# A change to a kernel

A Trainium2 kernel in raw Bass. Each change is traced through the code before it is run; then its result is given, and at the end why.

## The inputs

From the reference program:

~~~python
kernel_name = 'mk_conv_preact_d4_conv_nchw384_r4_a704d7'
~~~

The reference program's inputs, by name, type and shape:

~~~text
x: float32 [16, 96, 16, 16]
L0_conv_qkv_w: float32 [288, 96]
L0_conv_qkv_b: float32 [288]
L0_conv_proj_w: float32 [96, 96]
L0_conv_proj_b: float32 [96]
L0_conv_rpb_table: float32 [225, 12]
L0_conv_rel_index: int32 [64, 64]
L1_conv_w_qkv: float32 [96, 1152]
L1_conv_w_out: float32 [384, 96]
L1_conv_b_out: float32 [96]
L1_conv_pos_emb: float32 [15, 15]
L2_conv_w_dw: float32 [96, 1, 3, 3]
L2_conv_w_pw: float32 [96, 96, 1, 1]
L3_conv_q_w: float32 [96, 96]
L3_conv_q_gamma: float32 [96]
L3_conv_q_beta: float32 [96]
L3_conv_q_mean: float32 [96]
L3_conv_q_var: float32 [96]
L3_conv_k_w: float32 [96, 96]
L3_conv_k_gamma: float32 [96]
L3_conv_k_beta: float32 [96]
L3_conv_k_mean: float32 [96]
L3_conv_k_var: float32 [96]
L3_conv_v_w: float32 [96, 96]
L3_conv_v_gamma: float32 [96]
L3_conv_v_beta: float32 [96]
L3_conv_v_mean: float32 [96]
L3_conv_v_var: float32 [96]
L3_conv_p_w: float32 [96, 96]
L3_conv_p_gamma: float32 [96]
L3_conv_p_beta: float32 [96]
L3_conv_p_mean: float32 [96]
L3_conv_p_var: float32 [96]
~~~

## The kernel

This version passes the check below. Parts that the changes do not touch are left out, as marked.

~~~python
from contextlib import ExitStack
import numpy as np
import concourse.bass as bass
from concourse import mybir
F32 = mybir.dt.float32
BF16 = mybir.dt.bfloat16
I32 = mybir.dt.int32
ALU = mybir.AluOpType
ACT = mybir.ActivationFunctionType
AX = mybir.AxisListType
B, C, SIDE = 16, 96, 16
T = SIDE * SIDE
WIN, WT, NW = 8, 64, 4
HEADS, NP, NU, NH = 12, 3, 2, 2
GROUP = 3
EPS = 1e-5
NEG = -1e30
# ... lines 18 to 24 stand in the diff
INNER = HEADS * HD1
CONSTS = {}
# ... lines 27 to 31 left out
N_CONST = _at
# ... lines 33 to 54 left out
        src = (tok // WIN + w // 2 * 4) % WIN * WIN + (tok % WIN + w % 2 * 4) % WIN
# ... lines 56 to 66 left out
        self.v_uses = 2 if self.wide else 1
# ... lines 68 to 77 left out
        self.v_ready = sem(f"l{n}_v_ready")
# ... lines 79 to 93 left out
        self.y_ready = sem(f"l{n}_y_ready")
        self.residual = sem(f"l{n}_residual")
def build(nc, a, out):
    ctx = ExitStack()
    with ctx:
        ctx.enter_context(nc.allow_non_contiguous_dma(reason="small weights and tables, loaded once"))
        def sb(name, shape, dt=F32):
            return ctx.enter_context(nc.sbuf_tensor(name, shape, dt))
        def sem(name):
            return ctx.enter_context(nc.semaphore(name))
        bank = [ctx.enter_context(nc.psum_tensor(f"bank{i}", [128, 512], F32)) for i in range(8)]
# ... lines 105 to 108 left out
        ps_mix = bank[7]
        x = sb("x", [C, B * T])
        cst = sb("cst", [128, N_CONST])
        def const(name, rows=128):
            lo, hi = CONSTS[name]
            return cst[0:rows, lo:hi]
        ident = const("ident")
        ones = const("ones")
        w0_raw = sb("w0_raw", [C, 3, C])
        w0T = sb("w0T", [128, 2 * 128 + C])
# ... lines 119 to 122 left out
        p0T = sb("p0T", [128, C])
        p0_b = sb("p0_b", [C, 1])
        rel_bc = sb("rel_bc", [REL_LO, WT * WT], I32)
# ... lines 126 to 130 left out
        w1 = sb("w1", [128, 3 * INNER])
        p1 = sb("p1", [128, NP, C])
        p1_b = sb("p1_b", [C, 1])
        pos = sb("pos", [WT, WT])
        bias1 = sb("bias1", [128, NW, WT])
        dw = sb("dw", [C, 9])
        dw_u = sb("dw_u", [C, 9])
        pw_raw = sb("pw_raw", [C, C])
        pw_u = sb("pw_u", [C, C])
        pw_abs = sb("pw_abs", [C, 1])
        pwT = sb("pwT", [C, C])
        tapT = sb("tapT", [C, PE_TAPS, C])
        q_mean = sb("q_mean", [C, 4])
        w3_raw = sb("w3_raw", [C, 4, C])
        w3_rest = sb("w3_rest", [C, 2, 4 * C])
        w3_parts = sb("w3_parts", [128, 3, 4 * C], BF16)
        bn = sb("bn", [C, 4, 4])
        bn_r = sb("bn_r", [C, 4])
# ... lines 149 to 166 stand in the diff
        k0 = [sb(f"k0_{i}", [128, NU, T + WT]) for i in range(2)]
        v0 = [sb(f"v0_{i}", [128, NW * NP, NH, NH * NU * HD0]) for i in range(2)]
        q1 = [sb(f"q1_{i}", [128, 3, NW, 2, WT]) for i in range(2)]
        k1 = [sb(f"k1_{i}", [128, NU, NP, T + WT]) for i in range(2)]
        v1 = [sb(f"v1_{i}", [128, NW * NP, NH, NU * HD1]) for i in range(2)]
# ... lines 172 to 176 left out
        heads0 = [sb(f"heads0_{i}", [128, T]) for i in range(2)]
        heads1 = [sb(f"heads1_{i}", [128, NP, T]) for i in range(2)]
        y_attn = sb("y_attn", [C, T])
        pad = [sb(f"pad{i}", [C, SIDE + 2, 2, SIDE + 2]) for i in range(2)]
        conv = [sb(f"conv{i}", [C, 2 * SIDE, SIDE]) for i in range(2)]
        xn3 = sb("xn3", [C, 2 * T])
        spike_in = sb("spike_in", [128, 2 * T], BF16)
# ... lines 184 to 191 left out
        kv_parts = sb("kv_parts", [C, 2, 2, C], BF16)
        spike_a = sb("spike_a", [128, 2 * T], BF16)
# ... lines 194 to 212 stand in the diff
        def x_of(s, n=1):
            return x[:, bass.ds(s * T, n * T)]
# ... lines 215 to 218 left out
        def window_pieces(L, w):
# ... lines 220 to 229 left out
            if not wy:
                return [(lambda i: cols(i[:, half:half + WIN]), tok)]
            return [(lambda i, k=k: cols(i[:, k * 3 * half:(k * 3 + 1) * half]),
# ... lines 233 to 257 stand in the diff
                    at_ = u * 64 + p * NH * HD0
                    yield b0_qk[at_:at_ + NH * HD0, :], bias_qk[u, p % NP]
            for k in range(2):
                yield b0_v[:, k * C:(k + 1) * C], a["L0_conv_qkv_b"][2 * C:3 * C].unsqueeze(0).broadcast_to([128, C])
            for h in range(NH):
                for u in range(NU):
# ... lines 264 to 269 stand in the diff
                    yield (p1[(h * NU + u) * HD1:(h * NU + u + 1) * HD1, :, :],
                           a["L1_conv_w_out"].rearrange("(p u h d) c -> h u d p c", p=NP, u=NU, h=NH)[h, u])
            yield p1_b[:, :], a["L1_conv_b_out"].unsqueeze(1)
            yield dw[:, :], a["L2_conv_w_dw"].rearrange("c a y x -> c (a y x)")
            yield pw_raw[:, :], a["L2_conv_w_pw"].rearrange("o i y x -> o (i y x)")
            for j, name in enumerate("qkvp"):
# ... lines 276 to 289 stand in the diff
                count[0] += 1
                ins.then_inc(dve_prep, 1)
                dve.wait_ge(dve_prep, count[0])
            dve.wait_ge(w_in, W_IN)
            for t, n in ((0, REL_LO), (1, REL - REL_LO)):
                step(nc.vector.tensor_copy(table_parts[0:n, t, 0, :], table[0:n, t, :]))
                step(nc.vector.tensor_tensor(table_rest[0:n, 0, t, :], table[0:n, t, :], table_parts[0:n, t, 0, :], ALU.subtract))
# ... lines 297 to 330 stand in the diff
                for h in range(NH):
                    src = bank[2 + k0_ // BIAS_KEYS][0:WT, 0:n * 3 * HEADS] \
                        .rearrange("q (k part g h) -> q h g k part", k=n, part=3, h=NH)[:, h]
                    step(nc.vector.tensor_reduce(bias0[h * WT:(h + 1) * WT, :, k0_:k0_ + n], src, AX.X, ALU.add))
# ... lines 335 to 391 stand in the diff
                last = nc.tensor.transpose(bank[0][0:C, t * C:(t + 1) * C], w0_raw[:, t, :], ident[0:C, 0:C])
            last.then_inc(pe_prep, 1)
            nc.tensor.transpose(bank[1][0:C, 0:C], p0_raw[:, :], ident[0:C, 0:C]).then_inc(pe_prep, 1)
            pe.wait_ge(dve_prep, done["onehot"])
            for k in range(WT):
                for t, n in ((0, REL_LO), (1, REL - REL_LO)):
                    sel = onehot[0:n, t, :].rearrange("r (q k) -> r q k", k=WT)[:, :, k]
                    last = nc.tensor.matmul(
# ... lines 400 to 406 stand in the diff
                        def block44(ap, i, j):
                            return ap.rearrange("q (yb y xb x) -> q yb y xb x", yb=2, xb=2, y=4)[:, i, :, j, :]
                        last = nc.tensor.matmul(block44(ps_mix[:, w * WT:(w + 1) * WT], yb, xb),
# ... lines 410 to 460 stand in the diff
                        ("v", 0, "dve", 4), ("v", 1, "act", 4)]
# ... lines 462 to 493 left out
        def win_count(s, w):
            return s * NW + (w + 1)
# ... lines 496 to 524 left out
        def pe_scores(pe, L, s, w, half):
            if half == 0:
                if w == 0:
                    for i in range(L.qk_uses):
                        evacuated(pe, L, s, i)
                wait(pe, L.s.biased, win_count(s, w - 2))
            par = parity(s)
            keys = slice(w * WT, (w + 2) * WT)
            for g in range(half * NP, (half + 1) * NP):
                p, u = g // NU, g % NU
                if L.wide:
                    q, k = q1[par][:, p, w, :, :], k1[par][:, u, p, keys]
                else:
                    q, k = q0[par][:, w, p * NH:(p + 1) * NH, :], k0[par][:, u, keys]
                last = nc.tensor.matmul(ps_scores[w % 2][:, g * WT:(g + 2) * WT], q, k, start=True, stop=True)
            if half:
                last.then_inc(L.s.scores_ready, 1)
# ... lines 542 to 547 left out
        def pe_values(pe, L, s, w):
# ... lines 549 to 559 left out
            else:
# ... lines 561 to 564 left out
                for p in range(NP):
                    for h in range(NH):
                        last = nc.tensor.matmul(ps_heads[p * 32:(p + 1) * 32, w * WT:(w + 1) * WT],
# ... lines 568 to 570 left out
            last.then_inc(L.s.pv_done, 1)
# ... lines 572 to 577 stand in the diff
                    last = nc.tensor.matmul(o, p1[:, p, :], heads1[parity(s)][:, p, :], start=(p == 0), stop=(p == NP - 1))
            else:
                last = nc.tensor.matmul(o, p0T[:, :], heads0[parity(s)][:, :], start=True, stop=True)
            last.then_inc(L.s.out_ready, 1)
# ... lines 582 to 588 left out
        def act_heads(act, L, s, w):
            act.wait_ge(L.s.pv_done, win_count(s, w))
            if L.wide:
                nc.scalar.copy(heads1[parity(s)][:, :, w * WT:(w + 1) * WT],
                               ps_heads[:, 0:NP * WT].rearrange("r (p q) -> r p q", p=NP)).then_inc(L.s.heads_sb, 1)
            else:
                nc.scalar.copy(heads0[parity(s)][0:C, :], ps_heads[0:C, 0:T]).then_inc(L.s.heads_sb, 1)
        def act_out(act, L, s):
            act.wait_ge(L.s.out_ready, s + 1)
            wait(act, L.s.residual, s * L.adds)
            nc.scalar.activation(y_attn[:, :], ps_mix[0:C, 0:T], ACT.Identity,
                                 bias=(p1_b if L.wide else p0_b)[:, 0:1]).then_inc(L.s.y_ready, 1)
# ... lines 601 to 640 left out
        def evacuate(eng, who, L, s, i, first=0, end=99):
# ... lines 642 to 660 left out
        def evacuate_step(eng, who, L, s, w, nxt, nxt2):
            for ahead, i, first, end in L.evacs_at[w]:
                if nxt2 if ahead == 2 else nxt:
                    evacuate(eng, who, L, moved(s, ahead), i, first, end)
# ... lines 665 to 670 stand in the diff
                b = bias0[:, :, :]
            nc.vector.tensor_tensor(probs[w][:, :, :], ps_scores[w % 2][:, 0:NP * NU * WT].rearrange("p (g k) -> p g k", k=WT),
                                    b, ALU.add).then_inc(L.s.biased, 1)
            dve.wait_ge(L.s.biased, win_count(s, w))
            nc.vector.tensor_reduce(row_max[w][:, :], probs[w][:, :, :], AX.X, ALU.max).then_inc(L.s.maxed, 1)
        def dve_sum(dve, L, s, w):
            dve.wait_ge(L.s.exped, win_count(s, w))
            nc.vector.tensor_reduce(row_sum[w][:, :], probs[w][:, :, :], AX.X, ALU.add).then_inc(L.s.summed, 1)
            dve.wait_ge(L.s.summed, win_count(s, w))
            nc.vector.reciprocal(inv_sum[w][:, :], row_sum[w][:, :]).then_inc(L.s.inverted, 1)
        def dve_new_x(dve, L, s):
# ... lines 682 to 687 stand in the diff
                    tokens = xn[parity(s)][0:C, w, :].rearrange("c (y x) -> c y x", x=WIN)
                    nc.vector.tensor_scalar(of_tokens(tokens), of_image(image(x_of(s))), gn_mean[:, bass.ds(s * 1, 1)],
                                            gn_rstd[:, bass.ds(s * 1, 1)], ALU.subtract, ALU.mult).then_inc(L.s.xn_ready, 1)
# ... lines 691 to 696 left out
        def pool_scale(pool, L, s, w):
            pool.wait_ge(L.s.inverted, win_count(s, w))
            nc.gpsimd.tensor_tensor(probs[w][:, :, :], probs[w][:, :, :], by_row(inv_sum[w]),
                                    ALU.mult).then_inc(L.s.scaled, 1)
        def pool_residual(pool, L, s, half):
            parts = [(w, *part) for w in range(NW) for part in window_pieces(L, w)]
            n = len(parts) // 2
# ... lines 704 to 710 stand in the diff
        def at(s, w):
# ... lines 712 to 751 left out
        def pool_sample(pool, L, s, prev, nxt, nxt2):
            for w in range(NW):
                if w < 2 or nxt:
                    pool_shift(pool, L, *at(s, w + 2))
                if w < 3 or nxt:
# ... lines 757 to 807 stand in the diff
            dve_norm(dve, L, 1)
# ... lines 809 to 843 stand in the diff
            rows = pad[par][:, :, :, :].rearrange("c y b x -> c (y b) x")
# ... lines 845 to 873 left out
        def act_l2(act, j, par, nxt, nxt2):
            if nxt2:
                act.wait_ge(l2_pw, j + 1)
                act_pad(act, j + 2, par)
# ... lines 878 to 887 left out
        stored = [sem(f"l3_stored{i}") for i in range(2)]
        ATTN_SCALE = float(np.float32(12 ** -0.5 * 2)) / 64
        def act_l3_norm(act, j, par):
# ... lines 891 to 897 stand in the diff
            dve.wait_ge(l3["norm"], j * 2 + 2)
            nc.vector.tensor_scalar(rounded[:, :], xn3[:, :], 4.0, ROUND, ALU.min, ALU.add).then_inc(l3["spike_a0"], 1)
            dve.wait_ge(l3["spike_a0"], j + 1)
            wait(dve, l3["qkv"], j * 3)
            nc.vector.tensor_scalar(spike_in[0:C, :], rounded[:, :], ROUND, None, ALU.subtract).then_inc(l3["spike"], 1)
# ... lines 903 to 908 stand in the diff
                                            start=(part == 0), stop=(part == 2))
                last.then_inc(l3["qkv"], 1)
# ... lines 911 to 947 left out
            def step(ins):
                n[0] += 1
                ins.then_inc(l3["kv_step"], 1)
                dve.wait_ge(l3["kv_step"], j * 4 + n[0])
# ... lines 952 to 975 left out
            nc.vector.tensor_scalar(spike_a[0:C, :], rounded_a[:, :], ROUND, None, ALU.subtract).then_inc(l3["spike_a"], 1)
# ... lines 977 to 983 left out
        def act_l3_proj(act, j, par):
            act.wait_ge(l3["proj"], j + 1)
            wait(act, l3["out"], j)
            nc.scalar.activation(y3[:, :], bank[6][0:C, :], ACT.Identity, bias=bn_b[:, 3:4],
                                 scale=bn_s4[:, 3:4]).then_inc(l3["y"], 1)
# ... lines 989 to 995 stand in the diff
            sp.dma_start(out[bass.ds(j * 2, 2)].rearrange("b c h w -> c b (h w)"),
                         y_out[par][:, :].rearrange("c (b t) -> c b t", b=2)).then_inc(stored[par], 16)
        def pe_l3(pe, j, par, nxt, nxt2):
# ... lines 999 to 1005 left out
        def act_l3(act, j, par, nxt, nxt2):
            if nxt2:
                act_l3_norm(act, j + 2, par)
            act_l3_attn(act, j, par)
            if nxt:
                act_l3_turn(act, j + 1, 1 - par)
            if nxt2:
                act_l3_relu(act, j + 2, par)
            act_l3_proj(act, j, par)
# ... lines 1015 to 1022 left out
        def pool_l3(pool, j, par, nxt, nxt2):
# ... lines 1024 to 1093 stand in the diff
    import concourse.bacc as bacc
    from concourse.bass_utils import run_bass_kernel_spmd
# ... lines 1096 to 1106 left out
~~~

## The check

Each version is built for the chip and then run in the instruction-level simulator with its race detector on. The run must end, and the outputs must be finite and agree with the reference within bounds. A version can fail by a data race, a semaphore race, a deadlock, NaN or inf, wrong values, a read of memory that it has not written, or a refusal by the build. The simulator fills memory that was never written with NaN and refuses most reads of bytes that still belong to an earlier tile.

## Change 1, to the kernel above

~~~diff
--- before.py
+++ after.py
@@ -18,7 +18,7 @@
 ROUND = 12582912.0
 REL = (2 * WIN - 1) ** 2
 WARM = 8
-PE_TAPS = 5
+PE_TAPS = 4
 BIAS_KEYS = 13
 REL_LO = 113
 HD0, HD1 = C // HEADS, 32
@@ -149,18 +149,19 @@
         bn_s = sb("bn_s", [C, 4])
         bn_s4 = sb("bn_s4", [C, 4])
         bn_t = sb("bn_t", [C, 4])
+        bn_m = sb("bn_m", [C, 4])
         bn_b = sb("bn_b", [C, 4])
         ident_b = sb("ident_b", [C, C], BF16)
         stats = sb("stats", [C, 6 * B])
-        gn_sq = sb("gn_sq", [C, 2 * B])
-        gn_sum = sb("gn_sum", [C, 2 * B])
+        gn_sq = sb("gn_sq", [C, B])
+        gn_sum = sb("gn_sum", [C, B])
         gn_shift = sb("gn_shift", [C, B])
-        gn_in = sb("gn_in", [C, 2 * B])
-        gn_m2 = sb("gn_m2", [C, B])
-        gn_var = sb("gn_var", [C, B])
+        gn_in = sb("gn_in", [C, B])
+        gn_m2 = sb("gn_m2", [C, B // 2])
+        gn_var = sb("gn_var", [C, B // 2])
         gn_negmean = sb("gn_negmean", [C, B])
         gn_mean = sb("gn_mean", [C, B])
-        gn_veps = sb("gn_veps", [C, B])
+        gn_veps = sb("gn_veps", [C, B // 2])
         gn_rstd = sb("gn_rstd", [C, B])
         xn = [sb(f"xn{i}", [128, NW, WT]) for i in range(2)]
         q0 = [sb(f"q0_{i}", [128, NW, NP * NH, WT]) for i in range(2)]
@@ -194,19 +195,22 @@
         y3 = sb("y3", [C, 2 * T])
         y_out = [sb(f"y_out{i}", [C, 2 * T]) for i in range(2)]
         x_in = sem("x_in")
+        rel_in = sem("rel_in")
+        pos_in = sem("pos_in")
         w_in = sem("w_in")
-        bias_in = sem("bias_in")
+        late_in = sem("late_in")
+        zeroed = sem("zeroed")
         dve_prep = sem("dve_prep")
         pe_prep = sem("pe_prep")
         pool_prep = sem("pool_prep")
         stat = sem("stat")
+        gn_step = sem("gn_step")
         gn_pe = sem("gn_pe")
         gn_eps = sem("gn_eps")
         gn_done = sem("gn_done")
         L0, L1 = Attention(0, HD0), Attention(1, HD1)
         L0.s, L1.s = AttentionSems(sem, 0), AttentionSems(sem, 1)
         N_X = 4
-        BIAS_IN = 16 * (1 + WIN)
         def wait(eng, s, v):
             if not (isinstance(v, int) and v <= 0):
                 eng.wait_ge(s, v)
@@ -233,25 +237,24 @@
                      lambda t, k=k: tok(t[:, k * half:(k + 1) * half])) for k in range(2)]
         marks = {}
         block = ctx.enter_context(nc.Block())
-        loads = []
         @block.sync
         def _(sp):
+            sp.dma_start(rel_bc[:, :], a["L0_conv_rel_index"].rearrange("q k -> (q k)").unsqueeze(0)
+                         .broadcast_to([REL_LO, WT * WT])).then_inc(rel_in, 16)
             n = B // N_X
             for i in range(N_X):
                 sp.dma_start(x[:, i * n * T:(i + 1) * n * T].rearrange("c (b t) -> c b t", t=T),
                              a["x"][i * n:(i + 1) * n].rearrange("b c h w -> c b (h w)")).then_inc(x_in, 16)
-            sp.dma_start(rel_bc[:, :], a["L0_conv_rel_index"].rearrange("q k -> (q k)").unsqueeze(0)
-                         .broadcast_to([REL_LO, WT * WT])).then_inc(bias_in, 16)
             flipped = a["L1_conv_pos_emb"]
             for i in range(WIN):
                 src = bass.AP(tensor=flipped.tensor, offset=flipped.offset + i * (2 * WIN - 1),
                               ap=[[1, WIN], [2 * WIN - 1, WIN], [1, WIN]])
-                sp.dma_start(pos[i * WIN:(i + 1) * WIN, :].rearrange("q (y x) -> q y x", x=WIN), src).then_inc(bias_in, 16)
-        def weight_loads():
+                sp.dma_start(pos[i * WIN:(i + 1) * WIN, :].rearrange("q (y x) -> q y x", x=WIN), src).then_inc(pos_in, 16)
+        def first_loads():
             yield cst[:, :], a["consts"]
-            yield w0_raw[:, :, :], a["L0_conv_qkv_w"].rearrange("(t o) i -> o t i", o=C)
             yield table[:, 0, :], a["L0_conv_rpb_table"][0:REL_LO]
             yield table[0:REL - REL_LO, 1, :], a["L0_conv_rpb_table"][REL_LO:REL]
+            yield w0_raw[:, :, :], a["L0_conv_qkv_w"].rearrange("(t o) i -> o t i", o=C)
             bias_qk = a["L0_conv_qkv_b"].rearrange("(t p u e) -> u p e t", t=3, p=NP, u=NU)[:, :, :, 0:2]
             for u in range(NU):
                 for p in range(NP + 1):
@@ -264,6 +267,7 @@
                     yield (p0_raw[:, :].rearrange("o (p h u d) -> o h u p d", p=NP, h=NH, u=NU)[:, h, u],
                            a["L0_conv_proj_w"].rearrange("o (p u h d) -> o h u p d", p=NP, h=NH, u=NU)[:, h, u])
             yield p0_b[:, :], a["L0_conv_proj_b"].unsqueeze(1)
+        def late_loads():
             yield w1[0:C, :], a["L1_conv_w_qkv"]
             for h in range(NH):
                 for u in range(NU):
@@ -276,14 +280,31 @@
                 yield w3_raw[:, j, :], a[f"L3_conv_{name}_w"]
                 for i, what in enumerate(("gamma", "beta", "mean", "var")):
                     yield bn[:, i, j:j + 1], a[f"L3_conv_{name}_{what}"].unsqueeze(1)
-        loads = list(weight_loads())
-        W_IN = 16 * len(loads)
+        W_IN, LATE_IN = (16 * len(list(each())) for each in (first_loads, late_loads))
         @block.scalar
         def _(act):
-            for dst, src in loads:
+            for dst, src in first_loads():
                 act.dma_start(dst, src).then_inc(w_in, 16)
-        PE_W0, PE_P0, PE_BIAS, PE_POS, PE_PW_SUM, PE_PW, PE_W3 = range(1, 8)
+            for dst, src in late_loads():
+                act.dma_start(dst, src).then_inc(late_in, 16)
+        PE_W0, PE_P0, PE_BIAS, PE_POS, PE_W3, PE_PW_SUM, PE_PW = range(1, 8)
         done = {}
+        zero_buffers = [w0T[:, :], p0T[C:, :], *(t[C:, :, :] for t in xn), *(t[C:, :] for t in heads0),
+                        *(t[:, :, :] for t in k0),
+                        *(t[:, :, :, :] for t in v0), *(t[:, :, :, :] for t in v1),
+                        *(t[:, :, :, :] for t in k1), w1[C:, :],
+                        w3_parts[C:, :, :], spike_in[C:, :], spike_a[C:, :],
+                        *(t[:, :, :, :] for t in pad)]
+        def pool_prepare(pool):
+            for i, t in enumerate(zero_buffers):
+                nc.gpsimd.memset(t, 0.0).then_inc(zeroed, 1)
+                pool.wait_ge(zeroed, i + 1)
+            pool.wait_ge(w_in, W_IN)
+            pool.wait_ge(late_in, LATE_IN)
+            nc.gpsimd.tensor_scalar(bn_t[:, :], bn[:, 3, :], EPS, None, ALU.add).then_inc(pool_prep, 1)
+            pool.wait_ge(pool_prep, 1)
+            nc.gpsimd.tensor_tensor(bn_r[:, :], bn_t[:, :], const("minus_half", C).broadcast_to([C, 4]),
+                                    ALU.pow).then_inc(pool_prep, 1)
         def dve_prepare(dve):
             count = [0]
             def step(ins):
@@ -297,34 +318,61 @@
                 step(nc.vector.tensor_copy(table_parts[0:n, t, 1, :], table_rest[0:n, 0, t, :]))
                 step(nc.vector.tensor_tensor(table_rest[0:n, 1, t, :], table_rest[0:n, 0, t, :], table_parts[0:n, t, 1, :], ALU.subtract))
                 step(nc.vector.tensor_copy(table_parts[0:n, t, 2, :], table_rest[0:n, 1, t, :]))
-            dve.wait_ge(bias_in, BIAS_IN)
+            dve.wait_ge(rel_in, 16)
             lo = CONSTS["rows"][0]
             for t in range(2):
                 step(nc.vector.tensor_scalar(onehot[:, t, :], rel_bc[:, :], cst[0:REL_LO, lo + t:lo + t + 1], None,
                                              ALU.is_equal))
             done["onehot"] = count[0]
-            for v in v0 + v1:
-                step(nc.vector.memset(v[:, :, :, :], 0.0))
+            dve.wait_ge(x_in, 16 * N_X)
+            with dve.Fori(0, B) as s:
+                dve_stats(dve, 0, s)
+            dve.wait_ge(zeroed, len(zero_buffers))
             dve.wait_ge(pe_prep, PE_W0)
-            step(nc.vector.memset(w0T[:, :], 0.0))
             for u in range(NU):
                 step(nc.vector.tensor_copy(
                     w0T[0:C, 0:256].rearrange("c (t u r) -> c u t r", t=2, u=NU)[:, u, :, 0:48].rearrange("c t (p e) -> c t p e", p=NP),
                     bank[0][0:C, 0:2 * C].rearrange("c (t p u e) -> c u t p e", t=2, p=NP, u=NU)[:, u]))
             step(nc.vector.tensor_copy(w0T[0:C, 256:], bank[0][0:C, 2 * C:3 * C]))
-            for t in (w1[C:, :], p0T[C:, :]):
-                step(nc.vector.memset(t, 0.0))
-            for t in xn:
-                step(nc.vector.memset(t[C:, :, :], 0.0))
-            for t in heads0:
-                step(nc.vector.memset(t[C:, :], 0.0))
-            for k in k0:
-                step(nc.vector.memset(k[:, :, :], 0.0))
-            for k in k1:
-                step(nc.vector.memset(k[:, :, :, :], 0.0))
             dve.wait_ge(pe_prep, PE_P0)
             step(nc.vector.tensor_copy(p0T[0:C, :], bank[1][0:C, 0:C]))
             step(nc.vector.tensor_scalar(b0_q[:, :], const("qmask0"), b0_qk[:, 0:1], None, ALU.mult))
+            dve.wait_ge(late_in, LATE_IN)
+            step(nc.vector.tensor_reduce(pw_abs[:, :], pw_raw[:, :], AX.X, ALU.add, apply_absolute_value=True))
+            done["pw_abs"] = count[0]
+            step(nc.vector.tensor_reduce(q_mean[:, 0:1], dw[:, :], AX.X, ALU.add, apply_absolute_value=True))
+            step(nc.vector.tensor_scalar(q_mean[:, 0:1], q_mean[:, 0:1], 1.0 / 9, 1e-5, ALU.mult, ALU.max))
+            step(nc.vector.reciprocal(q_mean[:, 1:2], q_mean[:, 0:1]))
+            step(nc.vector.tensor_scalar(dw_u[:, :], dw[:, :], q_mean[:, 1:2], ROUND, ALU.mult, ALU.add))
+            step(nc.vector.tensor_scalar(dw_u[:, :], dw_u[:, :], ROUND, 1.0, ALU.subtract, ALU.min))
+            step(nc.vector.tensor_scalar(dw_u[:, :], dw_u[:, :], -1.0, None, ALU.max))
+            step(nc.vector.tensor_tensor(dw_u[:, :], dw_u[:, :], dw[:, :], ALU.subtract))
+            step(nc.vector.tensor_tensor(dw_u[:, :], dw_u[:, :], dw[:, :], ALU.add))
+            step(nc.vector.tensor_scalar(dw_u[:, :], dw_u[:, :], q_mean[:, 0:1], None, ALU.mult))
+            dve.wait_ge(pool_prep, 2)
+            step(nc.vector.tensor_tensor(bn_s[:, :], bn_r[:, :], bn[:, 0, :], ALU.mult))
+            step(nc.vector.tensor_scalar(bn_s4[:, :], bn_s[:, :], 0.25, None, ALU.mult))
+            step(nc.vector.tensor_tensor(bn_m[:, :], bn_s[:, :], bn[:, 2, :], ALU.mult))
+            step(nc.vector.tensor_tensor(bn_b[:, :], bn[:, 1, :], bn_m[:, :], ALU.subtract))
+            step(nc.vector.tensor_copy(ident_b[:, :], cst[0:C, 0:C]))
+            dve_group_norm(dve, 0, 0)
+            dve.wait_ge(pe_prep, PE_W3)
+            w3 = bank[1][0:C, C:5 * C]
+            step(nc.vector.tensor_copy(w3_parts[0:C, 0, :], w3))
+            step(nc.vector.tensor_tensor(w3_rest[:, 0, :], w3, w3_parts[0:C, 0, :], ALU.subtract))
+            step(nc.vector.tensor_copy(w3_parts[0:C, 1, :], w3_rest[:, 0, :]))
+            step(nc.vector.tensor_tensor(w3_rest[:, 1, :], w3_rest[:, 0, :], w3_parts[0:C, 1, :], ALU.subtract))
+            step(nc.vector.tensor_copy(w3_parts[0:C, 2, :], w3_rest[:, 1, :]))
+            dve.wait_ge(pe_prep, PE_PW_SUM)
+            step(nc.vector.tensor_scalar(q_mean[:, 2:3], bank[0][0:C, 0:1], 1.0 / (C * C), 1e-5, ALU.mult, ALU.max))
+            step(nc.vector.reciprocal(q_mean[:, 3:4], q_mean[:, 2:3]))
+            step(nc.vector.tensor_scalar(pw_u[:, :], pw_raw[:, :], q_mean[:, 3:4], ROUND, ALU.mult, ALU.add))
+            step(nc.vector.tensor_scalar(pw_u[:, :], pw_u[:, :], ROUND, 1.0, ALU.subtract, ALU.min))
+            step(nc.vector.tensor_scalar(pw_u[:, :], pw_u[:, :], -1.0, None, ALU.max))
+            step(nc.vector.tensor_tensor(pw_u[:, :], pw_u[:, :], pw_raw[:, :], ALU.subtract))
+            step(nc.vector.tensor_tensor(pw_u[:, :], pw_u[:, :], pw_raw[:, :], ALU.add))
+            step(nc.vector.tensor_scalar(pw_u[:, :], pw_u[:, :], q_mean[:, 2:3], None, ALU.mult))
+            done["pw_u"] = count[0]
             dve.wait_ge(pe_prep, PE_BIAS)
             for k0_ in range(0, WT, BIAS_KEYS):
                 n = min(BIAS_KEYS, WT - k0_)
@@ -335,57 +383,12 @@
             dve.wait_ge(pe_prep, PE_POS)
             step(nc.vector.tensor_tensor(bias1[:, :, :], ps_mix[:, 0:NW * WT].rearrange("p (w k) -> p w k", w=NW),
                                          const("masks").rearrange("p (w k) -> p w k", w=NW), ALU.add))
-            done["layer0"] = count[0]
-        def dve_prepare_late(dve):
-            count = [done["layer0"]]
-            def step(ins):
-                count[0] += 1
-                ins.then_inc(dve_prep, 1)
-                dve.wait_ge(dve_prep, count[0])
-            step(nc.vector.tensor_reduce(q_mean[:, 0:1], dw[:, :], AX.X, ALU.add, apply_absolute_value=True))
-            step(nc.vector.tensor_scalar(q_mean[:, 0:1], q_mean[:, 0:1], 1.0 / 9, 1e-5, ALU.mult, ALU.max))
-            step(nc.vector.reciprocal(q_mean[:, 1:2], q_mean[:, 0:1]))
-            step(nc.vector.tensor_scalar(dw_u[:, :], dw[:, :], q_mean[:, 1:2], ROUND, ALU.mult, ALU.add))
-            step(nc.vector.tensor_scalar(dw_u[:, :], dw_u[:, :], ROUND, 1.0, ALU.subtract, ALU.min))
-            step(nc.vector.tensor_scalar(dw_u[:, :], dw_u[:, :], -1.0, None, ALU.max))
-            step(nc.vector.tensor_tensor(dw_u[:, :], dw_u[:, :], dw[:, :], ALU.subtract))
-            step(nc.vector.tensor_tensor(dw_u[:, :], dw_u[:, :], dw[:, :], ALU.add))
-            step(nc.vector.tensor_scalar(dw_u[:, :], dw_u[:, :], q_mean[:, 0:1], None, ALU.mult))
-            step(nc.vector.tensor_reduce(pw_abs[:, :], pw_raw[:, :], AX.X, ALU.add, apply_absolute_value=True))
-            done["pw_abs"] = count[0]
-            dve.wait_ge(pe_prep, PE_PW_SUM)
-            step(nc.vector.tensor_scalar(q_mean[:, 2:3], bank[6][0:C, 0:1], 1.0 / (C * C), 1e-5, ALU.mult, ALU.max))
-            step(nc.vector.reciprocal(q_mean[:, 3:4], q_mean[:, 2:3]))
-            step(nc.vector.tensor_scalar(pw_u[:, :], pw_raw[:, :], q_mean[:, 3:4], ROUND, ALU.mult, ALU.add))
-            step(nc.vector.tensor_scalar(pw_u[:, :], pw_u[:, :], ROUND, 1.0, ALU.subtract, ALU.min))
-            step(nc.vector.tensor_scalar(pw_u[:, :], pw_u[:, :], -1.0, None, ALU.max))
-            step(nc.vector.tensor_tensor(pw_u[:, :], pw_u[:, :], pw_raw[:, :], ALU.subtract))
-            step(nc.vector.tensor_tensor(pw_u[:, :], pw_u[:, :], pw_raw[:, :], ALU.add))
-            step(nc.vector.tensor_scalar(pw_u[:, :], pw_u[:, :], q_mean[:, 2:3], None, ALU.mult))
-            done["pw_u"] = count[0]
             dve.wait_ge(pe_prep, PE_PW)
-            step(nc.vector.tensor_copy(pwT[:, :], bank[6][0:C, 0:C]))
+            step(nc.vector.tensor_copy(pwT[:, :], bank[0][0:C, C:2 * C]))
             for t in range(PE_TAPS):
                 tap = 9 - PE_TAPS + t
                 step(nc.vector.tensor_scalar(tapT[:, t, :], pwT[:, :], dw_u[:, tap:tap + 1], None, ALU.mult))
-            dve.wait_ge(pe_prep, PE_W3)
-            w3 = bank[7][0:C, 0:4 * C]
-            step(nc.vector.tensor_copy(w3_parts[0:C, 0, :], w3))
-            step(nc.vector.tensor_tensor(w3_rest[:, 0, :], w3, w3_parts[0:C, 0, :], ALU.subtract))
-            step(nc.vector.tensor_copy(w3_parts[0:C, 1, :], w3_rest[:, 0, :]))
-            step(nc.vector.tensor_tensor(w3_rest[:, 1, :], w3_rest[:, 0, :], w3_parts[0:C, 1, :], ALU.subtract))
-            step(nc.vector.tensor_copy(w3_parts[0:C, 2, :], w3_rest[:, 1, :]))
-            step(nc.vector.tensor_copy(ident_b[:, :], cst[0:C, 0:C]))
-            dve.wait_ge(pool_prep, 2)
-            step(nc.vector.tensor_tensor(bn_s[:, :], bn_r[:, :], bn[:, 0, :], ALU.mult))
-            step(nc.vector.tensor_scalar(bn_s4[:, :], bn_s[:, :], 0.25, None, ALU.mult))
-            step(nc.vector.tensor_tensor(bn_t[:, :], bn_s[:, :], bn[:, 2, :], ALU.mult))
-            step(nc.vector.tensor_tensor(bn_b[:, :], bn[:, 1, :], bn_t[:, :], ALU.subtract))
-            for t in (w3_parts[C:, :, :], spike_in[C:, :], spike_a[C:, :]):
-                step(nc.vector.memset(t, 0.0))
-            for i in range(2):
-                step(nc.vector.memset(pad[i][:, :, :, :], 0.0))
-            done["late"] = count[0]
+            done["all"] = count[0]
         def pe_prepare(pe):
             pe.wait_ge(w_in, W_IN)
             for t in range(3):
@@ -400,7 +403,9 @@
                         bank[2 + k // BIAS_KEYS][0:WT, k % BIAS_KEYS * 3 * HEADS:(k % BIAS_KEYS + 1) * 3 * HEADS],
                         sel, table_parts[0:n, t, :, :], start=(t == 0), stop=(t == 1))
             last.then_inc(pe_prep, 1)
-            pe.wait_ge(bias_in, BIAS_IN)
+            pe_group_norm(pe, 0, 0)
+            pe.wait_ge(pos_in, 16 * WIN)
+            pe.wait_ge(gn_step, STEPS)
             for w in range(NW):
                 for yb in range(2):
                     for xb in range(2):
@@ -410,51 +415,57 @@
                                                 const("perm", WT)[:, w * 128:(w + 1) * 128],
                                                 block44(pos[:, :], yb ^ (w // 2), xb ^ (w % 2)), start=True, stop=True)
             last.then_inc(pe_prep, 1)
-        def pe_prepare_late(pe):
             pe.wait_ge(dve_prep, done["pw_abs"])
-            nc.tensor.matmul(bank[6][0:C, 0:1], ones[0:C, 0:C], pw_abs[:, :], start=True, stop=True).then_inc(pe_prep, 1)
+            for j in range(4):
+                last = nc.tensor.transpose(bank[1][0:C, (1 + j) * C:(2 + j) * C], w3_raw[:, j, :], ident[0:C, 0:C])
+            last.then_inc(pe_prep, 1)
+            nc.tensor.matmul(bank[0][0:C, 0:1], ones[0:C, 0:C], pw_abs[:, :], start=True, stop=True).then_inc(pe_prep, 1)
             pe.wait_ge(dve_prep, done["pw_u"])
-            nc.tensor.transpose(bank[6][0:C, 0:C], pw_u[:, :], ident[0:C, 0:C]).then_inc(pe_prep, 1)
-            for j in range(4):
-                last = nc.tensor.transpose(bank[7][0:C, j * C:(j + 1) * C], w3_raw[:, j, :], ident[0:C, 0:C])
-            last.then_inc(pe_prep, 1)
+            nc.tensor.transpose(bank[0][0:C, C:2 * C], pw_u[:, :], ident[0:C, 0:C]).then_inc(pe_prep, 1)
         STEPS = 8
-        HALF = T // 2
-        def stat_base(layer):
-            return layer * (B + STEPS)
+        SPAN = T // 2
+        HB = B // 2
+        def gn_count(layer, half):
+            return layer * 2 + half + 1
         def dve_stats(dve, layer, s, n=1):
             for j in range(n):
                 nc.vector.bn_stats(stats[:, bass.ds((s + j) * 6, 6)], x_of(s + j)).then_inc(stat, 1)
-        def dve_group_norm(dve, layer):
-            n = [stat_base(layer) + B]
+        def dve_group_norm(dve, layer, half):
+            n = [(gn_count(layer, half) - 1) * STEPS]
             def step(ins):
                 n[0] += 1
-                ins.then_inc(stat, 1)
-                dve.wait_ge(stat, n[0])
-            dve.wait_ge(stat, n[0])
-            mean, m2 = (stats[:, :].rearrange("c (n k) -> c k n", k=3)[:, k, :] for k in (1, 2))
+                ins.then_inc(gn_step, 1)
+                dve.wait_ge(gn_step, n[0])
+            dve.wait_ge(stat, layer * B + (half + 1) * HB)
+            of = slice(half * HB, (half + 1) * HB)
+            pairs = slice(half * B, (half + 1) * B)
+            mean, m2 = (stats[:, :].rearrange("c (n k) -> c k n", k=3)[:, k, pairs] for k in (1, 2))
             sides = stats[:, :].rearrange("c (b e k) -> c e k b", e=2, k=3)
-            step(nc.vector.tensor_tensor(gn_in[:, 0:B], sides[:, 0, 1, :], sides[:, 1, 1, :], ALU.add))
+            step(nc.vector.tensor_tensor(gn_in[:, 0:HB], sides[:, 0, 1, of], sides[:, 1, 1, of], ALU.add))
             step(nc.vector.tensor_tensor(gn_sq[:, :], mean, mean, ALU.mult))
-            step(nc.vector.scalar_tensor_tensor(gn_sum[:, :], gn_sq[:, :], float(HALF), m2, ALU.mult, ALU.add))
+            step(nc.vector.scalar_tensor_tensor(gn_sum[:, :], gn_sq[:, :], float(SPAN), m2, ALU.mult, ALU.add))
             both = gn_sum[:, :].rearrange("c (b e) -> c e b", e=2)
-            step(nc.vector.tensor_tensor(gn_in[:, B:2 * B], both[:, 0, :], both[:, 1, :], ALU.add))
-            dve.wait_ge(gn_pe, layer + 1)
-            step(nc.vector.tensor_scalar(gn_mean[:, :], ps_mix[0:C, 0:B], float(HALF), None, ALU.mult))
-            step(nc.vector.tensor_scalar(gn_negmean[:, :], gn_mean[:, :], -1.0, None, ALU.mult))
-            step(nc.vector.tensor_tensor(gn_m2[:, :], gn_mean[:, :], gn_mean[:, :], ALU.mult))
-            step(nc.vector.tensor_tensor(gn_var[:, :], ps_mix[0:C, B:2 * B], gn_m2[:, :], ALU.subtract))
-        def pool_group_norm(pool, layer):
-            pool.wait_ge(stat, stat_base(layer) + B + STEPS)
+            step(nc.vector.tensor_tensor(gn_in[:, HB:2 * HB], both[:, 0, :], both[:, 1, :], ALU.add))
+            dve.wait_ge(gn_pe, gn_count(layer, half))
+            step(nc.vector.tensor_scalar(gn_mean[:, of], ps_mix[0:C, 0:HB], float(SPAN), None, ALU.mult))
+            step(nc.vector.tensor_scalar(gn_negmean[:, of], gn_mean[:, of], -1.0, None, ALU.mult))
+            step(nc.vector.tensor_tensor(gn_m2[:, :], gn_mean[:, of], gn_mean[:, of], ALU.mult))
+            step(nc.vector.tensor_tensor(gn_var[:, :], ps_mix[0:C, HB:2 * HB], gn_m2[:, :], ALU.subtract))
+        def pool_group_norm(pool, layer, half):
+            n = gn_count(layer, half)
+            of = slice(half * HB, (half + 1) * HB)
+            pool.wait_ge(gn_step, n * STEPS)
             nc.gpsimd.tensor_scalar(gn_veps[:, :], gn_var[:, :], EPS, None, ALU.add).then_inc(gn_eps, 1)
-            pool.wait_ge(gn_eps, layer + 1)
-            nc.gpsimd.tensor_tensor(gn_rstd[:, :], gn_veps[:, :], const("minus_half", C).broadcast_to([C, B]),
+            pool.wait_ge(gn_eps, n)
+            nc.gpsimd.tensor_tensor(gn_rstd[:, of], gn_veps[:, :], const("minus_half", C).broadcast_to([C, HB]),
                                     ALU.pow).then_inc(gn_done, 1)
-            pool.wait_ge(gn_done, 2 * layer + 1)
-            nc.gpsimd.tensor_tensor(gn_shift[:, :], gn_negmean[:, :], gn_rstd[:, :], ALU.mult).then_inc(gn_done, 1)
-        def pe_group_norm(pe, layer):
-            pe.wait_ge(stat, stat_base(layer) + B + 4)
-            nc.tensor.matmul(ps_mix[0:C, 0:2 * B], const("group_mean", C), gn_in[:, :], start=True, stop=True).then_inc(gn_pe, 1)
+            pool.wait_ge(gn_done, 2 * n - 1)
+            nc.gpsimd.tensor_tensor(gn_shift[:, of], gn_negmean[:, of], gn_rstd[:, of], ALU.mult).then_inc(gn_done, 1)
+        def gn_ready(eng, layer, half):
+            eng.wait_ge(gn_done, 2 * gn_count(layer, half))
+        def pe_group_norm(pe, layer, half):
+            pe.wait_ge(gn_step, (gn_count(layer, half) - 1) * STEPS + 4)
+            nc.tensor.matmul(ps_mix[0:C, 0:2 * HB], const("group_mean", C), gn_in[:, :], start=True, stop=True).then_inc(gn_pe, 1)
         def qkv_plan(L):
             if L.wide:
                 return [("qk", 0, "act", 4), ("qk", 1, "dve", 4), ("qk", 2, "act", 4),
@@ -572,6 +583,8 @@
         def pe_out(pe, L, s):
             pe.wait_ge(L.s.heads_sb, win_count(s, 3) if L.wide else s + 1)
             wait(pe, L.s.y_ready, s * 1)
+            half_norms = gn_count(L.n, 1) + (isinstance(s, int) and s >= B - 3)
+            pe.wait_ge(gn_step, half_norms * STEPS)
             o = ps_mix[0:C, 0:T]
             if L.wide:
                 for p in range(NP):
@@ -665,6 +678,8 @@
         def dve_scores(dve, L, s, w):
             dve.wait_ge(L.s.scores_ready, win_count(s, w))
             wait(dve, L.s.transposed, win_count(s, w - 4))
+            if isinstance(s, int) and s == 0 and L.n:
+                dve.wait_ge(L0.s.transposed, win_count(B - 1, w))
             if L.wide:
                 b = bias1[:, w, :].unsqueeze(1).broadcast_to([128, NP * NU, WT])
             else:
@@ -682,6 +697,8 @@
             dve.wait_ge(L.s.residual, s * L.adds + L.adds)
             dve_stats(dve, L.n + 1, s)
         def dve_norm(dve, L, s):
+            if isinstance(s, int) and s < 2 and L.n:
+                dve.wait_ge(L0.s.v_ready, (B - 1 + s) * L0.v_uses)
             wait(dve, L.s.v_ready, s * L.v_uses - L.v_uses)
             for w in range(NW):
                 for of_image, of_tokens in window_pieces(L, w):
@@ -704,7 +721,7 @@
             if half == 0:
                 pool.wait_ge(L.s.y_ready, s + 1)
             for w, of_image, of_tokens in parts[half * n:(half + 1) * n]:
-                pool.wait_ge(gn_done, 2 * L.n + 2)
+                pool.wait_ge(gn_done, 2 * gn_count(L.n, 0))
                 part = of_image(image(x_of(s)))
                 nc.gpsimd.tensor_tensor(part, of_tokens(y_attn[:, w * WT:(w + 1) * WT].rearrange("c (y x) -> c y x", x=WIN)),
                                         part, ALU.add).then_inc(L.s.residual, 1)
@@ -757,51 +774,65 @@
                     pool_scale(pool, L, *at(s, w + 1))
                 if w >= 2 and prev:
                     pool_residual(pool, L, moved(s, -1), w - 2)
-        def attention_loop(eng, L, body):
+        def attention_loop(eng, L, body, half_norm):
             body(eng, L, 0, 0, True, True)
+            if half_norm:
+                half_norm(eng, L.n, 1)
             body(eng, L, 1, 1, True, True)
+            if eng is nc.vector:
+                gn_ready(eng, L.n, 1)
             with eng.Fori(0, B // 2 - 2) as i:
                 for par in range(2):
                     body(eng, L, Sample(i + 1, par), 2, True, True)
+            if half_norm:
+                half_norm(eng, L.n + 1, 0)
             body(eng, L, B - 2, 2, True, False)
             body(eng, L, B - 1, 2, False, False)
         def first_uses(L):
             return [(0, 0, L.qk_uses + L.v_uses), (1, 0, L.uses_at[3][2])]
+        def pe_attention_norm(pe, layer, half):
+            if half == 0:
+                pe.wait_ge((L0, L1)[layer - 1].s.y_ready, B - 3)
+            else:
+                if layer:
+                    pe.wait_ge(L0.s.y_ready, B)
+            pe_group_norm(pe, layer, half)
+        def pe_last_values(pe, L):
+            pe_values(pe, L, B - 1, 3)
         def pe_stay_warm(pe, n):
             for _ in range(n):
                 nc.tensor.matmul(ps_heads[:, :], ident, cst[:, 0:512], start=True, stop=True)
-        def pe_attention(pe, L):
-            pe_group_norm(pe, L.n)
+        def pe_first(pe, L, before):
+            if before:
+                pe_last_values(pe, before)
             (_, _, n), second = first_uses(L)
             pe_qkv(pe, L, 0, 0, L.qk_uses)
-            for half in range(2):
-                pe_scores(pe, L, 0, 0, half)
-            for half in range(2):
-                pe_scores(pe, L, 0, 1, half)
+            if before:
+                pe_out(pe, before, B - 1)
+            for w in range(2):
+                for half in range(2):
+                    pe_scores(pe, L, 0, w, half)
             pe_qkv(pe, L, 0, L.qk_uses, n)
             pe_qkv(pe, L, *second)
             for half in range(2):
                 pe_scores(pe, L, 0, 2, half)
             pe_stay_warm(pe, WARM)
-            attention_loop(pe, L, pe_sample)
-            pe_values(pe, L, B - 1, 3)
-            pe_out(pe, L, B - 1)
         def evacuate_first(eng, who, L, s, i0, i1):
             for i in range(i0, i1):
                 later = [first for ahead, use, first, _ in L.evacs_at[0] if use == i]
                 evacuate(eng, who, L, s, i, 0, later[0] if s == 1 and later else 99)
-        def act_attention(act, L):
+        def act_first(act, L, before):
+            if before:
+                act_heads(act, before, B - 1, 3)
             evacuate_first(act, "act", L, 0, 0, L.qk_uses)
+            if before:
+                act_out(act, before, B - 1)
             act_exp(act, L, 0, 0)
             evacuate_first(act, "act", L, 0, L.qk_uses, L.qk_uses + L.v_uses)
             act_exp(act, L, 0, 1)
             evacuate_first(act, "act", L, *first_uses(L)[1])
-            attention_loop(act, L, act_sample)
-            act_heads(act, L, B - 1, 3)
-            act_out(act, L, B - 1)
-        def dve_attention(dve, L):
-            dve_group_norm(dve, L.n)
-            dve.wait_ge(gn_done, 2 * L.n + 1)
+        def dve_first(dve, L, before):
+            gn_ready(dve, L.n, 0)
             dve_norm(dve, L, 0)
             evacuate_first(dve, "dve", L, 0, 0, L.qk_uses)
             dve_scores(dve, L, 0, 0)
@@ -809,35 +840,42 @@
             dve_scores(dve, L, 0, 1)
             evacuate_first(dve, "dve", L, 0, L.qk_uses, L.qk_uses + L.v_uses)
             dve_sum(dve, L, 0, 0)
+            if before:
+                dve_new_x(dve, before, B - 2)
             evacuate_first(dve, "dve", L, *first_uses(L)[1])
-            attention_loop(dve, L, dve_sample)
-            dve_new_x(dve, L, B - 2)
-            dve_new_x(dve, L, B - 1)
-        def pool_attention(pool, L):
-            pool_group_norm(pool, L.n)
+            if before:
+                dve_new_x(dve, before, B - 1)
+        def pool_first(pool, L, before):
             pool_shift(pool, L, 0, 0)
+            if before:
+                for half in range(2):
+                    pool_residual(pool, before, B - 1, half)
             pool_shift(pool, L, 0, 1)
             pool_scale(pool, L, 0, 0)
-            attention_loop(pool, L, pool_sample)
-            for half in range(2):
-                pool_residual(pool, L, B - 1, half)
         PAIRS = B // 2
         N2 = 2 * T
-        def pair_loop(eng, body):
+        def pair_loop(eng, body, after_first, before_last):
             body(eng, 0, 0, True, True)
+            after_first(eng)
             body(eng, 1, 1, True, True)
+            pair_loop_rest(eng, body, before_last)
+        def pair_loop_rest(eng, body, before_last=None):
             with eng.Fori(0, PAIRS // 2 - 2) as i:
                 for par in range(2):
                     body(eng, i * 2 + (2 + par), par, True, True)
+            if before_last:
+                before_last(eng)
             body(eng, PAIRS - 2, 0, True, False)
             body(eng, PAIRS - 1, 1, False, False)
+        def nothing(eng):
+            pass
         def x_pair(j):
             return x[:, bass.ds(j * N2, N2)]
         l2_norm, l2_tap, l2_pw, l2_res = sem("l2_norm"), sem("l2_tap"), sem("l2_pw"), sem("l2_res")
         def act_pad(act, j, par):
             for k in range(2):
                 s = j * 2 + k
-                act.wait_ge(gn_done, 6)
+                act.wait_ge(gn_done, 2 * gn_count(2, 0))
                 nc.scalar.activation(pad[par][:, 1:SIDE + 1, k, 1:SIDE + 1], image(x_of(s)), ACT.Identity,
                                      bias=gn_shift[:, bass.ds(s, 1)], scale=gn_rstd[:, bass.ds(s, 1)]).then_inc(l2_norm, 1)
         def tap_of(par, t):
@@ -891,7 +929,7 @@
             wait(act, l3["spike_a0"], j * 1)
             for k in range(2):
                 s = j * 2 + k
-                act.wait_ge(gn_done, 8)
+                act.wait_ge(gn_done, 2 * gn_count(3, 0))
                 nc.scalar.activation(xn3[:, k * T:(k + 1) * T], x_of(s), ACT.Relu, bias=gn_shift[:, bass.ds(s, 1)],
                                      scale=gn_rstd[:, bass.ds(s, 1)]).then_inc(l3["norm"], 1)
         def dve_l3_spike(dve, j, par):
@@ -903,6 +941,8 @@
         def pe_l3_qkv(pe, j, par):
             pe.wait_ge(l3["spike"], j + 1)
             wait(pe, l3["relu"], j * 3)
+            if isinstance(j, int) and j == 0:
+                pe.wait_ge(l2_res, PAIRS)
             for i in range(3):
                 for part in range(3):
                     last = nc.tensor.matmul(bank[i][0:C, :], w3_parts[:, part, i * C:(i + 1) * C], spike_in[:, :],
@@ -989,7 +1029,7 @@
         def pool_l3_out(pool, j, par):
             pool.wait_ge(l3["y"], j + 1)
             wait(pool, stored[par], j * 8 - par * 8)
-            pool.wait_ge(gn_done, 8)
+            pool.wait_ge(gn_done, 2 * gn_count(3, 0))
             nc.gpsimd.tensor_tensor(y_out[par][:, :], y3[:, :], x_pair(j), ALU.add).then_inc(l3["out"], 1)
         def sp_l3(sp, j, par, nxt, nxt2):
             sp.wait_ge(l3["out"], j + 1)
@@ -1024,70 +1064,93 @@
             pool_l3_out(pool, j, par)
         @block.vector
         def _(dve):
-            dve.wait_ge(x_in, 16 * N_X)
-            with dve.Fori(0, B) as s:
-                dve_stats(dve, 0, s)
+            def norm_2(dve):
+                dve_group_norm(dve, 2, 1)
+            def norm_3(dve):
+                dve_group_norm(dve, 3, 0)
+            def norm_3b(dve):
+                dve_group_norm(dve, 3, 1)
             dve_prepare(dve)
-            dve_attention(dve, L0)
-            dve_attention(dve, L1)
-            dve_group_norm(dve, 2)
-            dve_prepare_late(dve)
+            dve_first(dve, L0, None)
+            attention_loop(dve, L0, dve_sample, dve_group_norm)
+            dve_first(dve, L1, L0)
+            attention_loop(dve, L1, dve_sample, dve_group_norm)
             dve_depthwise(dve, 0, 0)
-            pair_loop(dve, dve_l2)
-            dve_group_norm(dve, 3)
+            dve_new_x(dve, L1, B - 2)
+            dve_new_x(dve, L1, B - 1)
+            pair_loop(dve, dve_l2, norm_2, norm_3)
             dve_l3_spike(dve, 0, 0)
             dve_l3_round(dve, 0, 0)
             dve_l3_spike(dve, 1, 1)
             dve_l3_kv(dve, 0, 0)
             dve_l3_round(dve, 1, 1)
-            pair_loop(dve, dve_l3)
+            pair_loop(dve, dve_l3, norm_3b, nothing)
         @block.tensor
         def _(pe):
+            def norm_2(pe):
+                pe_group_norm(pe, 2, 1)
+            def norm_3(pe):
+                pe_group_norm(pe, 3, 0)
+            def norm_3b(pe):
+                pe_group_norm(pe, 3, 1)
             pe_prepare(pe)
-            pe.wait_ge(dve_prep, done["layer0"])
-            pe_attention(pe, L0)
-            pe_attention(pe, L1)
-            pe_group_norm(pe, 2)
-            pe_prepare_late(pe)
-            pe.wait_ge(dve_prep, done["late"])
+            pe.wait_ge(dve_prep, done["all"])
+            pe_first(pe, L0, None)
+            attention_loop(pe, L0, pe_sample, pe_attention_norm)
+            pe_first(pe, L1, L0)
+            attention_loop(pe, L1, pe_sample, pe_attention_norm)
+            pe_last_values(pe, L1)
+            pe_out(pe, L1, B - 1)
             pe_pointwise(pe, 0, 0)
-            pair_loop(pe, pe_l2)
-            pe_group_norm(pe, 3)
+            pair_loop(pe, pe_l2, norm_2, norm_3)
             pe_l3_qkv(pe, 0, 0)
             pe_l3_turn(pe, 0, 0)
             pe_l3_kv(pe, 0, 0)
             pe_l3_qkv(pe, 1, 1)
-            pair_loop(pe, pe_l3)
+            pair_loop(pe, pe_l3, norm_3b, nothing)
         @block.scalar
         def _(act):
-            act.wait_ge(dve_prep, done["layer0"])
-            act.wait_ge(w_in, W_IN)
-            act_attention(act, L0)
-            act_attention(act, L1)
-            act.wait_ge(dve_prep, done["late"])
+            act.wait_ge(dve_prep, done["all"])
+            act.wait_ge(late_in, LATE_IN)
+            act_first(act, L0, None)
+            attention_loop(act, L0, act_sample, None)
+            act_first(act, L1, L0)
+            attention_loop(act, L1, act_sample, None)
+            act_heads(act, L1, B - 1, 3)
+            act_out(act, L1, B - 1)
             act_pad(act, 0, 0)
             act_pad(act, 1, 1)
-            pair_loop(act, act_l2)
+            act_l2(act, 0, 0, True, True)
+            act_l2(act, 1, 1, True, True)
+            gn_ready(act, 2, 1)
+            pair_loop_rest(act, act_l2)
             act_l3_norm(act, 0, 0)
             act_l3_relu(act, 0, 0)
             act_l3_norm(act, 1, 1)
             act_l3_turn(act, 0, 0)
             act_l3_relu(act, 1, 1)
-            pair_loop(act, act_l3)
+            act_l3(act, 0, 0, True, True)
+            act_l3(act, 1, 1, True, True)
+            gn_ready(act, 3, 1)
+            pair_loop_rest(act, act_l3)
         @block.gpsimd
         def _(pool):
-            pool_attention(pool, L0)
-            pool_attention(pool, L1)
-            pool_group_norm(pool, 2)
-            nc.gpsimd.tensor_scalar(bn_t[:, :], bn[:, 3, :], EPS, None, ALU.add).then_inc(pool_prep, 1)
-            pool.wait_ge(pool_prep, 1)
-            nc.gpsimd.tensor_tensor(bn_r[:, :], bn_t[:, :], const("minus_half", C).broadcast_to([C, 4]),
-                                    ALU.pow).then_inc(pool_prep, 1)
-            pool_group_norm(pool, 3)
-            pair_loop(pool, pool_l3)
+            def norm_3b(pool):
+                pool_group_norm(pool, 3, 1)
+            pool_prepare(pool)
+            pool_group_norm(pool, 0, 0)
+            pool_first(pool, L0, None)
+            attention_loop(pool, L0, pool_sample, pool_group_norm)
+            pool_first(pool, L1, L0)
+            attention_loop(pool, L1, pool_sample, pool_group_norm)
+            for half in range(2):
+                pool_residual(pool, L1, B - 1, half)
+            pool_group_norm(pool, 2, 1)
+            pool_group_norm(pool, 3, 0)
+            pair_loop(pool, pool_l3, norm_3b, nothing)
         @block.sync
         def _(sp):
-            pair_loop(sp, sp_l3)
+            pair_loop(sp, sp_l3, nothing, nothing)
             for one in stored:
                 sp.wait_ge(one, 16 * PAIRS // 2)
 def kernel(**inputs):
~~~

### Trace

1. Hunks in order.
- `PE_TAPS` 5→4: shape of `tapT`, tap index 9-PE_TAPS+t.
- Tiles: `bn_m` added; `gn_sq`, `gn_sum`, `gn_in`, `gn_m2`, `gn_var`, `gn_veps` halved.
- Semaphores `rel_in`, `pos_in`, `late_in`, `zeroed`, `gn_step` added; `bias_in` dropped.
- Loads split into first and late.
- Zeroing and the bn `pow` move to `pool_prepare`.
- `dve_prepare` absorbs stats, group norm (0,0) and the late part; w3 now in bank 1, pw in bank 0.
- `pe_prepare` likewise.
- Group norm split into halves of 8 samples.
- New waits in `pe_out`, `dve_scores`, `dve_norm`, `pe_l3_qkv`.
- Loops take a half-norm hook; layer boundaries overlap (`*_first` with `before`).
- Engine bodies rewired.

2. Shapes. `stats` is [96,96]; with k=3 there are 32 pairs, and `pairs` takes 16, matching `gn_sq` [C,16]. `sides[..., of]` gives 8, matching `gn_in[:, 0:HB]`. The matmul writes 16 columns of bank 7, read as 0:8 and 8:16. `dve_group_norm` has exactly 8 `step` calls, so STEPS=8 holds. SBUF shrinks apart from 16 bytes for `bn_m`.

3. Preparation order for deadlock. PE: w0 (pe_prep 1), p0 (2), onehot wait, bias (3), group norm wait gn_step≥4, `gn_step`≥8, pos (4), `pw_abs` wait, w3 (5), sum (6), `pw_u` wait, pw (7). DVE: onehot, stats, `zeroed`, waits 1, 2, `late_in`, `pw_abs`, `pool_prep` 2, group norm, waits 5, 6, `pw_u`, 3, 4, 7. Pool reaches `pool_prep` 2 from loads alone. Each PE wait is fed by a DVE step earlier than the DVE wait it serves. No cycle. `done["pw_u"]` is set while the vector block is traced, ahead of the tensor block.

4. PSUM in preparation. w3 goes to bank 1 columns 96..479, within 512. PE gets there after `done["pw_abs"]`, which follows the DVE copies out of banks 0 and 1. The next PE writes hit bank 0 column 0 while DVE may read bank 1: different banks. The write to bank 0 columns 96..191 waits for `pw_u`, after DVE read column 0. The pos matmuls write bank 7 after gn_step≥8, so the DVE reads of the norm are over. Bias banks 2..6 (5 groups of 13 keys) are untouched by PE afterwards until `done["all"]`.

5. Zeroed buffers. DVE waits `len(zero_buffers)` before filling `w0T`. PE and ACT wait `done["all"]`, which follows it. The list covers w0T, p0T, xn, heads0, k0, v0, v1, k1, w1, w3_parts, spike_in, spike_a, pad: every memset removed from DVE has its entry. `bn_t` is no longer rewritten by DVE; `bn_m` is written before `bn_b` reads it.

6. Reused norm tiles. Could DVE overwrite `gn_var` while Pool still reads it? (0,0)→(0,1): `gn_ready(dve, L.n, 0)` opens `dve_first`. (0,1)→(1,0): `gn_ready(eng, L.n, 1)` after body 1, if `eng is nc.vector` holds for the block's argument, as the raw style suggests. (2,0)→(2,1): the ACT pads wait gn_done and DVE's depthwise consumes them, though its waiting line is left out. (3,0)→(3,1): `dve_l3_spike` waits l3["norm"], which ACT raises only after gn_done. `gn_in` is guarded by the gn_pe wait.

7. Stats by half. (0,1) runs after body 0, before any `dve_new_x` overwrites samples 8..15. (1,0) runs after body 13; with new_x two behind, 12 samples are in, so stat is 28 against 24 needed. (1,1) needs 32: `dve_first` has done 14 and 15. (2,1) needs 48, reached by the two new_x calls before the pair loop; pair 0 touches only samples 0 and 1 of `stats`. (3,0) needs 56; bodies 0..5 have run, the stats line being left out. In each case samples 0..7 or 8..15 are the ones read.

8. Bank 7 in attention. After body 0, PE writes the norm, and `pe_out(0)` waits gn_count(L.n,1)*8: 16 for L0, 32 for L1. Norm (1,0) waits y_ready≥13, so ACT has read outputs 0..12. `pe_out(13)` waits 24 through the `s >= B - 3` term. Norm (1,1) waits L0 y_ready≥16 before the matmul, which also protects output 15. Closed on both sides.

9. Boundary L0→L1 as a cycle question. PE: values(15,3), qkv(L1,0), out(15), scores. ACT: heads(15,3), evacuate, act_out(15), exp(0,0). Pool: shift(L1,0,0), residual 15, shift(0,1). DVE: norm, evacuate, scores, new_x(14) late, new_x(15) last. `pe_out(15)` needs heads_sb 16, from ACT's first instruction; Pool's shift is fed by DVE's scores, behind `pe_out` on PE but with no need of Pool. Residual needs y_ready 16, from act_out, before ACT waits for any shift. No cycle appears.

10. Boundary reuse. `probs[w]`: new wait on L0 `transposed`, win_count(15,w). `xn`: new wait on v_ready 15 or 16 times uses. `ps_scores`: PE waits for evacuation of L1's qk 1 on DVE, which stands after all L0 scores there. `ps_heads` in the warm matmuls: `pe_out(15)` waited heads_sb. `y_attn`: act_out(L1,0) depends on all four L1 windows, and DVE scores for window 2 follow new_x(15), which waited for residual 15. q, k, v and heads are separate per layer.

11. L1→L2. PE's last `pe_out` depends on the L1 heads and so on earlier evacuations. ACT pads 0..3 use half 0; `gn_ready(act, 2, 1)` precedes pair 4's pad. The L3 norms mirror this with `gn_ready(act, 3, 1)`. `l2_res` covers L2's banks before L3's qkv.

12. Norms inside the pair loops write bank 7 columns 0..15. Printed L3 lines use banks 0, 1, 2 and 6; the banks of turn, kv and attention, and of L2's pointwise, are left out. If one of them used bank 7, PE has no gn_step wait there. Nothing printed shows such use. Whether `PE_TAPS` is hard-coded in the hidden tap loop is likewise unseen; `tapT` and its index follow the constant.

13. Weighing. No printed line yields a fault. The riskiest new access is the half norm in bank 7 beside `pe_out`, closed by `pe.wait_ge(gn_step, half_norms * STEPS)` and the y_ready waits. The residual risk is a race on bank 7 or at a layer boundary in unseen lines. The forecast is a pass.

Verdict before the run: it passes the check (chance of passing: 73 in 100).

### Result

The version passed the check.

## Why change 1 passed

A near version failed with a data race:

~~~text
RaceCondition: Serialization hazard (Pool instruction with Q7 core 6 writing SBUF partitions 96-111 then Pool instruction with Q7 core 0 writing SBUF partitions 96-111): the earlier instruction is Pool instruction #5 and engine Pool is only synchronized with Pool instructions through #4 when the current instruction issues; two Q7 cores both reading, or both writing, the same 16 SBUF partitions at the same time can corrupt data and hang the Pool engine (seen on trn2 hardware). Make the Pool engine wait for the earlier instruction's completion before it issues the current one.
Earlier instruction:
[cut]
~~~

From that version to this one:

~~~diff
--- before.py
+++ after.py
@@ -297,6 +297,7 @@
                         *(t[:, :, :, :] for t in pad)]
         def pool_prepare(pool):
-            for t in zero_buffers:
+            for i, t in enumerate(zero_buffers):
                 nc.gpsimd.memset(t, 0.0).then_inc(zeroed, 1)
+                pool.wait_ge(zeroed, i + 1)
             pool.wait_ge(w_in, W_IN)
             pool.wait_ge(late_in, LATE_IN)
~~~

The easiest place to break was the new `pool_prepare`, which runs every memset in a row on Pool. `C` is 96. `w0T[:, :]` starts at partition 0, so Q7 core 6 writes partitions 96-111. The next entry, `p0T[C:, :]`, starts at 96, so core 0 writes those same partitions. The tiles are different, but the two cores touch the same 16 partitions. The same switch recurs later in the list, from `k1` to `w1[C:, :]`.

The near version had only `.then_inc(zeroed, 1)`. Its message names core 6 and then core 0 on partitions 96-111, with Pool synchronized only through #4 when #5 was still open. The pair is likely `w0T` and `p0T`; the instruction text is cut. In this version `pool.wait_ge(zeroed, i + 1)` follows each memset, so every one completes before the next issues.

The deciding rule comes from the message: two Q7 cores must not both read or both write the same 16 partitions at once. The Trainium skill's GPSIMD engine reference supports the ordering part: consecutive Pool instructions are no barrier between cores, and a completion semaphore wait is. Final readiness of the buffers rests separately on `dve.wait_ge(zeroed, len(zero_buffers))`.

The trace in hindsight. The forecast was right, but its reasons miss the main risk. Step 5 checked that each buffer is zeroed and that readers wait for it. It never asked whether consecutive Pool memsets may overlap, and did not cite `pool.wait_ge(zeroed, i + 1)`.

Step 4 has a false count: "5 groups of 13 keys". With 64 keys there are four groups of 13 and one of 12; banks 2 to 6 are still right.

Steps 6, 7, 8, 10 and 12 rest partly on left-out lines: the depthwise waits, the order inside the sample bodies, and the banks of the hidden L2 and L3 code. The simulator pass shows no race there under its rules; behaviour on a chip is not run.

To carry over. When memsets move to Pool, list the instructions with their start partitions: a full-height tile followed by a `[C:]` slice puts different Q7 cores on the same partitions, even in different tiles, and needs a completion wait or an explicit drain between them.
